# A change to a kernel

A Trainium2 kernel in Tile. Each change is traced through the code before it is run; then its result is given, and at the end why.

## The inputs

From the reference program:

~~~python
kernel_name = 'mk_conv_attn_hybrid_d4_conv_nchw256_a631f3'
~~~

The reference program's inputs, by name, type and shape:

~~~text
x: float32 [2, 256, 32, 32]
L0_conv_Wq: float32 [256, 256]
L0_conv_bq: float32 [256]
L0_conv_Wk: float32 [256, 256]
L0_conv_bk: float32 [256]
L0_conv_Wv: float32 [256, 256]
L0_conv_bv: float32 [256]
L0_conv_Wo: float32 [256, 256]
L0_conv_bo: float32 [256]
L1_conv_gn_w: float32 [256]
L1_conv_gn_b: float32 [256]
L1_conv_w_in: float32 [1536, 256]
L1_conv_w_out: float32 [256, 512]
L1_conv_b_out: float32 [256]
L2_attn_w_qkv: float32 [768, 256]
L2_attn_b_qkv: float32 [768]
L2_attn_rel_pos: float32 [8, 127]
L2_attn_w_out: float32 [256, 256]
L2_attn_b_out: float32 [256]
L2_ffn_Wr: float32 [256, 8]
L2_ffn_br: float32 [8]
L2_ffn_ln_g: float32 [8, 256]
L2_ffn_ln_b: float32 [8, 256]
L2_ffn_W1: float32 [8, 256, 1024]
L2_ffn_b1: float32 [8, 1024]
L2_ffn_W2: float32 [8, 1024, 256]
L2_ffn_b2: float32 [8, 256]
L3_attn_Wt: float32 [256, 32]
L3_attn_Wx: float32 [256, 32]
L3_attn_bh: float32 [32]
L3_attn_Wa: float32 [32, 1]
L3_attn_ba: float32 [1]
L3_ffn_gate_w: float32 [256, 8]
L3_ffn_gate_b: float32 [8]
L3_ffn_W1: float32 [8, 256, 512]
L3_ffn_b1: float32 [8, 512]
L3_ffn_W2: float32 [8, 512, 256]
L3_ffn_b2: float32 [8, 256]
~~~

## The kernel

This version passes the check below. Parts that the changes do not touch are left out, as marked.

~~~python
from contextlib import ExitStack
import numpy as np
import concourse.bacc as bacc
import concourse.bass as bass
import concourse.tile as tile
from concourse import mybir
from concourse._compat import with_exitstack
from concourse.bass_utils import run_bass_kernel_spmd
from concourse.masks import make_identity
F32 = mybir.dt.float32
BF16 = mybir.dt.bfloat16
I32 = mybir.dt.int32
# ... lines 13 to 15 left out
AX = mybir.AxisListType
PSUM = bass.MemoryType.PSUM
P = 128
B, C, N = 2, 256, 1024
T = B * N
NT = T // P
CC = C // P
CH = 512
NCH = T // CH
WIN = 64
SHIFT = WIN // 2
E = 8
MASKED = -1.0e30
SAFE = 50.0
# ... lines 30 to 32 left out
def broadcast(ap, shape):
    return ap.unsqueeze(len(shape) - 1).to_broadcast(shape)
class Stack:
    def __init__(self, ctx, tc, ins, out):
        self.tc, self.nc, self.ins, self.out = tc, tc.nc, ins, out
        nc = self.nc
        self.const = ctx.enter_context(tc.tile_pool(name="const", bufs=1))
        self.small = ctx.enter_context(tc.tile_pool(name="small", bufs=4))
        self.ident = self.const.tile([P, P], F32, name="ident")
        make_identity(nc, self.ident)
        self.ones = self.const.tile([P, P], F32, name="ones")
        nc.gpsimd.memset(self.ones, 1.0)
        self.halves = self.const.tile([P, P], BF16, name="halves")
        nc.gpsimd.memset(self.halves, 0.0)
# ... lines 47 to 52 stand in the diff
        if view is not None:
            src = src.rearrange(view, **kw)
        t = pool.tile(list(shape or src.shape), F32, name=f"sb_{name}")
        (engine or self.nc.sync).dma_start(out=t, in_=src)
        return t
    def load_row(self, pool, name):
        src = self.ins[name]
        t = pool.tile([P, src.shape[0]], F32, name=f"sb_{name}")
        self.nc.scalar.dma_start(out=t, in_=src.partition_broadcast(P))
        return t
    def rsqrt(self, var, eps):
        nc = self.nc
        n = var.shape[1]
        t = self.small.tile([P, n], F32, name="rs_t", tag=f"rs_t{n}")
        nc.vector.tensor_scalar(t, var, eps, None, ALU.add)
        nc.scalar.activation(t, t, AF.Sqrt)
        r = self.small.tile([P, n], F32, name="rs_r", tag=f"rs_r{n}")
        nc.vector.reciprocal(r, t)
        return r
    def layer_norm(self, dst, src, eps):
        nc = self.nc
        st = self.small.tile([P, NT, 6], F32, name="ln_st", bufs=2)
        mv = self.small.tile([P, NT, 2], F32, name="ln_mv", bufs=2)
# ... lines 76 to 79 left out
        for i in range(NT):
            nc.vector.tensor_scalar(
                dst[:, i, :], src[:, i, :], mv[:, i, 0:1], rs[:, i : i + 1], ALU.subtract, ALU.mult
            )
    def to_channels(self, dst, src, psum):
        nc = self.nc
        for g in range(NT // 4):
            for c in range(CC):
                ps = psum.tile([P, 4, P], F32, name="tr")
                for k in range(4):
                    nc.tensor.transpose(ps[:, k, :], src[:, 4 * g + k, c * P : (c + 1) * P], self.ident)
                to = dst[:, c, g * 4 * P : (g + 1) * 4 * P].rearrange("p (k t) -> p k t", k=4)
                if c % 2:
                    nc.scalar.copy(to, ps)
                else:
                    nc.vector.tensor_copy(to, ps)
    def attention(self, chunks, pools, group):
        nc = self.nc
        p_t, p_o, p_r, sb = pools
        steps = [(c, j) for c in chunks for j in range(c["n"])]
        weights = {}
        def score(n):
# ... lines 102 to 107 left out
            nc.scalar.activation(e, ps, AF.Exp)
# ... lines 109 to 117 left out
        def accumulate(n):
# ... lines 119 to 121 left out
            e = weights.pop(n)
# ... lines 123 to 131 left out
        def divide(c):
            ps = p_r.tile([P, CH], F32, name="ps_row")
            for r in range(2):
                nc.tensor.matmul(
                    ps[64 * r : 64 * r + 64, :], lhsT=self.ones[:, 0:64], rhs=c["sum"][:, r, :],
# ... lines 137 to 139 left out
            nc.vector.reciprocal(den, ps)
            nc.vector.tensor_tensor(c["o"](), c["po"], den, ALU.mult)
        todo = {}
        later = lambda at, *fs: todo.setdefault(at, []).extend(fs)
        at = 0
# ... lines 145 to 154 left out
        for g in range(-1, at + 2):
# ... lines 156 to 161 left out
            for f in todo.pop(g, []):
                f()
    def attention_pools(self, ctx, group):
        pool = lambda name, bufs: ctx.enter_context(self.tc.tile_pool(name=name, bufs=bufs, space=PSUM))
        sb = ctx.enter_context(self.tc.tile_pool(name="att_sb", bufs=2))
        n = (3, 1, 1) if group > 2 else (2, 2, 2)
        return *(pool(name, k) for name, k in zip(("p_t", "p_o", "p_r"), n)), sb
    def squares(self, sb, p_r, src, to):
        nc = self.nc
        n = src.shape[1]
        sq = sb.tile([P, n], BF16, name="sq", tag=f"sq{n}", bufs=2)
        nc.gpsimd.tensor_tensor(sq, src, src, ALU.mult)
        for j in range(n // CH):
            ps = p_r.tile([P, CH], F32, name="ps_row")
            nc.tensor.matmul(ps, lhsT=self.halves, rhs=sq[:, j * CH : (j + 1) * CH], start=True, stop=True)
            nc.vector.tensor_reduce(to[:, j : j + 1], ps, AX.X, ALU.max)
    def bound(self, p_r, qs, ks, at):
        nc = self.nc
        m = self.small.tile([P, 2], F32, name="bd_m")
        nc.vector.tensor_reduce(m[:, 0:1], qs, AX.X, ALU.max)
        nc.vector.tensor_reduce(m[:, 1:2], ks, AX.X, ALU.max)
        ps = p_r.tile([1, 2, P], F32, name="ps_bd", tag="ps_row")
        for r in range(2):
            nc.tensor.transpose(ps[:, r, :], m[:, r : r + 1], self.ident)
        one = self.small.tile([1, 2], F32, name="bd_one")
        nc.vector.tensor_reduce(one, ps, AX.X, ALU.max)
# ... lines 188 to 198 stand in the diff
            w = ctx.enter_context(tc.tile_pool(name="l0_w", bufs=1))
            big = ctx.enter_context(tc.tile_pool(name="l0_big", bufs=1))
            wq, wv = (self.load(w, n, "(c p) o -> p c o", p=P) for n in ("wq", "wv"))
            wk = w.tile([P, CC, 4, 2, 64], F32, name="sb_wk2")
            for c in range(CC):
                for r in range(2):
                    nc.scalar.dma_start(
                        out=wk[:, c, :, r, :],
                        in_=self.ins["wk"][c * P : (c + 1) * P].rearrange("p (h d) -> p h d", d=64),
                    )
            wo = self.load(w, "wo", "(c p) o -> p c o", p=P)
            bq, bk, bo = (self.load(w, n) for n in ("bq", "bk2", "bo"))
            bv = self.load_row(w, "bv")
# ... lines 212 to 214 left out
            with tc.tile_pool(name="l0_xn", bufs=1) as xp, tc.tile_pool(
                name="l0_ps", bufs=4, space=PSUM
            ) as psum:
                xn = self.group_norm0(xp, psum, xT)
                def project(to, weight, bias, scale, t):
                    ps = psum.tile([P, CH], F32, name="ps_qk", tag="ps_row")
                    for c in range(CC):
                        nc.tensor.matmul(
                            ps, lhsT=weight(c), rhs=xn[:, c, t * CH : (t + 1) * CH],
                            start=(c == 0), stop=(c == CC - 1),
                        )
                    nc.vector.tensor_scalar(to[:, t * CH : (t + 1) * CH], ps, bias, scale, ALU.add, ALU.mult)
                for t in range(NCH):
                    for h in range(4):
                        project(
# ... lines 230 to 232 left out
                    for o in range(CC):
                        project(
                            q[:, o, :], lambda c: wq[:, c, o * P : (o + 1) * P], bq[:, o : o + 1], 0.125, t
                        )
                    for i in range(t * CH // P, (t + 1) * CH // P):
                        ps = psum.tile([P, C], F32, name="ps_v", tag="ps_row")
# ... lines 239 to 250 left out
            qs = big.tile([P, CC * NCH], F32, name="qs")
            ks = big.tile([P, 4 * NCH], F32, name="ks")
# ... lines 253 to 262 left out
            def chunk(t, o):
                def prepare():
                    if o == 0:
                        outs[t] = sb.tile([P, CC, CH], F32, name="oT")
# ... lines 267 to 277 left out
            chunks = [chunk(t, o) for t in range(NCH) for o in range(CC)]
            chunks[0]["extras"] = [
                *(lambda o=o: self.squares(sb, p_r, q[:, o, :], qs[:, o * NCH : (o + 1) * NCH]) for o in range(CC)),
                *(lambda h=h: self.squares(sb, p_r, k[:, h, :], ks[:, h * NCH : (h + 1) * NCH]) for h in range(4)),
# ... lines 282 to 284 left out
    def group_norm0(self, xp, psum, xT):
# ... lines 286 to 305 left out
        mean, var = self.pool_stats(xp, psum, mv, lambda ps, r: nc.tensor.matmul(
# ... lines 307 to 339 left out
    def group_norm1(self, w, psum, xT):
        nc = self.nc
        whole = w.tile([P, P], F32, name="whole")
        nc.gpsimd.memset(whole, 1.0 / C)
# ... lines 344 to 351 left out
        def average(ps, rows):
            for o in range(CC):
                for c in range(CC):
                    nc.tensor.matmul(
                        ps[:, o * B : (o + 1) * B], lhsT=whole, rhs=rows[:, c * B : (c + 1) * B],
                        start=(c == 0), stop=(c == CC - 1),
                    )
        mean, var = self.pool_stats(w, psum, mv, average)
        return mean, self.rsqrt(var, 1e-5)
    def layer1(self, xT, w_in, w_out, gn_w, gn_b, b_out):
        tc, nc = self.tc, self.nc
        HEADS, HID = 8, 512
        PAIRS = HEADS // 2
        with ExitStack() as ctx:
            w = ctx.enter_context(tc.tile_pool(name="l1_w", bufs=1))
            big = ctx.enter_context(tc.tile_pool(name="l1_big", bufs=1))
            qk = ctx.enter_context(tc.tile_pool(name="l1_qk", bufs=3))
# ... lines 369 to 371 left out
            xn, v, oT, q, k = {}, {}, {}, {}, {}
            qs = w.tile([P, B * PAIRS * 2], F32, name="qs")
            ks = w.tile([P, B * PAIRS * 2], F32, name="ks")
            def image(b):
                xn[b] = big.tile([P, CC, N], F32, name="xn", bufs=2)
                for c in range(CC):
                    j = c * B + b
                    nc.vector.tensor_scalar(
                        xn[b][:, c, :], xT[:, c, b * N : (b + 1) * N],
                        mean[:, j : j + 1], rs[:, j : j + 1], ALU.subtract, ALU.mult,
                    )
                    nc.vector.tensor_scalar(
                        xn[b][:, c, :], xn[b][:, c, :], gn_w[:, c : c + 1], gn_b[:, c : c + 1],
                        ALU.mult, ALU.add,
                    )
                v[b] = big.tile([P, N // P, HID], F32, name="v", bufs=2)
                oT[b] = big.tile([P, PAIRS, N], F32, name="oT")
                for i in range(N // P):
# ... lines 390 to 395 left out
                    nc.scalar.copy(v[b][:, i, :], ps)
            def heads(b, pair):
                for part, to, scale, sums in ((0, q, 0.125, qs), (1, k, 1.0, ks)):
                    to[b, pair] = qk.tile([P, N], F32, name="qh" if part == 0 else "kh")
                    for t in range(N // CH):
# ... lines 401 to 407 left out
                        nc.scalar.activation(to[b, pair][:, t * CH : (t + 1) * CH], ps, AF.Copy, scale=scale)
# ... lines 409 to 412 left out
            def output(b):
                for t in range(N // CH):
                    for o in range(CC):
                        ps = p_r.tile([P, CH], F32, name="ps_row")
                        for c in range(PAIRS):
                            nc.tensor.matmul(
                                ps, lhsT=w_out[:, c, o * P : (o + 1) * P],
                                rhs=oT[b][:, c, t * CH : (t + 1) * CH],
# ... lines 421 to 423 left out
                        nc.vector.scalar_tensor_tensor(x, ps, b_out[:, o : o + 1], x, ALU.add, ALU.add)
            def chunk(b, pair, t):
# ... lines 426 to 435 left out
                cols = slice(t * CH, (t + 1) * CH)
                return {
                    "prepare": prepare,
                    "n": N // P,
                    "q": lambda: q[b, pair][:, cols],
                    "k": lambda j: [
                        k[b, pair][64 * r : 64 * r + 64, j * P : (j + 1) * P] for r in range(2)
                    ],
                    "v": lambda j: [v[b][:, j, (2 * pair + r) * 64 : (2 * pair + r + 1) * 64] for r in range(2)],
                    "o": lambda: oT[b][:, pair, cols],
                    "finish": finish,
                    "extras": [lambda: measure(b, pair)] if t == 0 else [],
                }
            self.attention(
                [chunk(b, p, t) for b in range(B) for p in range(PAIRS) for t in range(N // CH)], pools, 2
            )
# ... lines 452 to 567 stand in the diff
        ctx = ExitStack()
        tmp = ctx.enter_context(self.tc.tile_pool(name="dp_tmp", bufs=1))
        iota = lambda t, pattern, base, by: nc.gpsimd.iota(
            t, pattern=pattern, base=base, channel_multiplier=by, allow_small_or_imprecise_dtypes=True
        )
        self.iota_lo = tl("lo", [P, P])
        iota(self.iota_lo, [[1, P]], 0, 0)
        self.iota_hi = tl("hi", [P, HALVES])
        iota(self.iota_hi, [[1, HALVES]], 0, 0)
        self.iota_block = tl("block", [1, BLOCKS])
        iota(self.iota_block, [[1, BLOCKS]], 0, 0)
        self.partition = tl("partition", [P, 1])
        iota(self.partition, [[0, 1]], 0, 1)
        self.spare = tl("spare", [P, HALVES])
        iota(self.spare, [[P, HALVES]], P + 2 * T, 1)
        self.number = tl("number", [P, 2, NT])
        iota(self.number, [[NT, 2], [1, NT]], 1, 0)
        before = tmp.tile([P, P], F32, name="dp_before")
# ... lines 586 to 589 left out
        self.before = tl("before_bf", [P, P], BF16)
        nc.vector.tensor_copy(self.before, before)
        d = tmp.tile([P, P + E], I32, name="dp_d")
        iota(d, [[1, P + E]], 0, -1)
        low = tmp.tile([P, P + E], I32, name="dp_low")
        nc.vector.tensor_scalar(low, d, E - 1, None, ALU.bitwise_and)
        same = tmp.tile([P, P + E], F32, name="dp_same")
# ... lines 597 to 599 left out
        self.earlier = tl("earlier", [P, P + E], BF16)
        nc.vector.tensor_tensor(self.earlier, same, later, ALU.mult)
        self.ones_bf = tl("ones", [P, P], BF16)
        nc.vector.memset(self.ones_bf, 1.0)
        self.one_e = tl("one_e", [P, E])
        nc.vector.memset(self.one_e, 1.0)
        ctx.close()
    def route(self, pool, psum, uT, wr, br, normalise):
        nc = self.nc
        shape = [P, NT, E]
        tl = lambda name, s=shape: pool.tile(s, F32, name=name)
        ps = psum.tile(shape, F32, name="ps_router", tag="tr")
        for i in range(NT):
            for c in range(CC):
                nc.tensor.matmul(
                    ps[:, i, :], lhsT=uT[:, c, i * P : (i + 1) * P], rhs=wr[:, c, :],
                    start=(c == 0), stop=(c == CC - 1),
                )
        rank = tl("rank", [P, E])
# ... lines 619 to 621 left out
        over_tokens = lambda a: a.unsqueeze(1).to_broadcast(shape)
        one = tl("rt_one", [P, NT])
        lg, p, eq, h0, h1 = (tl(f"rt_{n}") for n in ("lg", "p", "eq", "h0", "h1"))
        top = tl("rt_top", [P, 2, NT])
        nc.vector.tensor_tensor(lg, ps, over_tokens(br), ALU.add)
        nc.vector.tensor_reduce(one, lg, AX.X, ALU.max)
        nc.vector.tensor_tensor(lg, lg, broadcast(one, shape), ALU.subtract)
        nc.scalar.activation(lg, lg, AF.Exp)
        nc.vector.tensor_reduce(one, lg, AX.X, ALU.add)
        nc.vector.reciprocal(one, one)
        nc.vector.tensor_tensor(p, lg, broadcast(one, shape), ALU.mult)
        left = p
        for k, hot in enumerate((h0, h1)):
            nc.vector.tensor_reduce(top[:, k, :], left, AX.X, ALU.max)
            nc.vector.tensor_tensor(eq, left, broadcast(top[:, k, :], shape), ALU.is_equal)
            nc.vector.tensor_tensor(eq, eq, over_tokens(rank), ALU.mult)
            nc.vector.tensor_reduce(one, eq, AX.X, ALU.max)
            nc.vector.tensor_tensor(hot, over_tokens(rank), broadcast(one, shape), ALU.is_equal)
            if hot is h0:
                nc.vector.scalar_tensor_tensor(lg, hot, -2.0, p, ALU.mult, ALU.add)
                left = lg
        if normalise:
            nc.vector.tensor_tensor(one, top[:, 0, :], top[:, 1, :], ALU.add)
            nc.vector.reciprocal(one, one)
            nc.vector.tensor_tensor(top, top, one.unsqueeze(1).to_broadcast([P, 2, NT]), ALU.mult)
        return (h0, h1), top
    def dispatch(self, pool, psum, hots):
        nc = self.nc
        tl = lambda name, shape, dtype=F32: pool.tile(shape, dtype, name=f"dp_{name}")
        W = NT * E
        flat = lambda a: a.rearrange("p i e -> p (i e)")
        chosen = tl("chosen", [P, W], BF16)
        nc.vector.tensor_tensor(chosen, flat(hots[0]), flat(hots[1]), ALU.add)
        ps = psum.tile([P, 1], F32, name="ps_count", tag="tr")
        nc.tensor.matmul(ps, lhsT=chosen, rhs=self.ones_bf[:, 0:1], start=True, stop=True)
        count = tl("count", [P, P], BF16)
        nc.vector.tensor_scalar(count, self.ones_bf, ps, None, ALU.mult)
        ps = psum.tile([P, W + E], F32, name="ps_place", tag="tr")
# ... lines 660 to 662 left out
        blocks = tl("blocks", [P, E], I32)
        nc.vector.tensor_scalar(blocks, ps[:, W:], float(BLOCK - 1), None, ALU.add)
        nc.vector.tensor_scalar(blocks, blocks, BLOCK.bit_length() - 1, None, ALU.arith_shift_right)
        number, end, base = (tl(n, [P, E]) for n in ("number", "end", "base"))
        nc.vector.tensor_copy(number, blocks)
        nc.vector.tensor_tensor_scan(end, self.one_e, number, 0.0, ALU.mult, ALU.add)
        nc.vector.tensor_tensor(base, end, number, ALU.subtract)
        nc.vector.tensor_scalar(base, base, float(BLOCK), 1.0, ALU.mult, ALU.add)
        shape = [P, NT, E]
        place = tl("place", shape)
        nc.vector.tensor_tensor(
            place, ps[:, 0:W].rearrange("p (i e) -> p i e", e=E), base.unsqueeze(1).to_broadcast(shape), ALU.add
        )
        slot = tl("slot", [P, 2, NT])
# ... lines 677 to 706 left out
        spare, row = tl("spare", [P, HALVES]), tl("row", [P, HALVES])
# ... lines 708 to 722 left out
    def experts(self, t, rows, slots, top, w1, w2, hid, scaled, finish=lambda g: None):
# ... lines 724 to 728 left out
        with ExitStack() as ctx:
            wp = ctx.enter_context(tc.tile_pool(name="ex_w", bufs=2))
            sb = ctx.enter_context(tc.tile_pool(name="ex_sb", bufs=2))
# ... lines 732 to 814 left out
    def additive_attention(self, t, u, uT):
        tc, nc = self.tc, self.nc
        U, R = 32, 4
        with ExitStack() as ctx:
            w = ctx.enter_context(tc.tile_pool(name="aa_w", bufs=1))
            sb = ctx.enter_context(tc.tile_pool(name="aa_sb", bufs=2))
# ... lines 821 to 832 left out
            J, M = 4, U // R
# ... lines 834 to 836 left out
            for r in range(R):
                rows = slice(r * U, (r + 1) * U)
# ... lines 839 to 843 left out
            with tc.tile_pool(name="aa_ps", bufs=2, space=PSUM) as psum:
                for g in range(NCH):
                    for n in ("wt", "wx"):
# ... lines 847 to 857 left out
                        for r in range(R):
                            rows = slice(r * U, (r + 1) * U)
# ... lines 860 to 864 left out
            p_t = ctx.enter_context(tc.tile_pool(name="aa_t", bufs=1, space=PSUM))
            p_v = ctx.enter_context(tc.tile_pool(name="aa_v", bufs=2, space=PSUM))
            def scores(i, between):
                keys = kT[:, (i // (N // P)) * N : (i // (N // P) + 1) * N]
                pe = p_e.tile([P, 2, CH], F32, name="ps_e")
                for m in range(M):
                    for j in range(J):
                        h = sb.tile([P, 2, CH], F32, name="th", bufs=6)
                        nc.scalar.activation(
                            h, keys.rearrange("p (a b) -> p a b", a=2), AF.Tanh,
                            bias=qb[:, i, j * M + m : j * M + m + 1],
                        )
                        for a in range(2):
                            nc.tensor.matmul(
                                pe[U * j : U * (j + 1), a, :], lhsT=pick[:, m, :], rhs=h[:, a, :],
                                start=(m == 0), stop=(m == M - 1),
                            )
                    if m == 0:
                        between()
                return pe
            def softmax(pe):
                m, nb, s, rec = (self.small.tile([P, 1], F32, name=f"aa_{n}") for n in ("m", "nb", "s", "rec"))
# ... lines 887 to 893 left out
            def values(i, p, rec):
                b = i // (N // P)
                pt = p_t.tile([P, N // P, P], F32, name="ps_pt")
                for j in range(N // P):
                    nc.tensor.transpose(pt[:, j, :], p[:, j * P : (j + 1) * P], self.ident)
                ptT = sb.tile([P, N // P, P], F32, name="ptT")
                nc.vector.tensor_copy(ptT, pt)
                av = p_v.tile([P, C], F32, name="ps_v")
                for j in range(N // P):
                    nc.tensor.matmul(
                        av, lhsT=ptT[:, j, :], rhs=u[:, b * (N // P) + j, :],
                        start=(j == 0), stop=(j == N // P - 1),
                    )
                nc.vector.scalar_tensor_tensor(t[:, i, :], av, rec, t[:, i, :], ALU.mult, ALU.add)
# ... lines 908 to 914 left out
    def run(self):
        tc, nc, ins = self.tc, self.nc, self.ins
        with ExitStack() as ctx:
            with tc.tile_pool(name="xT", bufs=1, side="right") as xp:
# ... lines 919 to 929 left out
                with tc.tile_pool(name="tok_ps", bufs=4, space=PSUM) as psum:
                    for i in range(NT):
                        ps = psum.tile([P, CC, P], F32, name="tr")
                        for c in range(CC):
                            nc.tensor.transpose(ps[:, c, :], xT[:, c, i * P : (i + 1) * P], self.ident)
                        to = t[:, i, :].rearrange("p (c d) -> p c d", c=CC)
# ... lines 936 to 939 left out
            tok2 = ctx.enter_context(tc.tile_pool(name="tok2", bufs=1))
            u = tok2.tile([P, NT, C], F32, name="u")
            uT = tok2.tile([P, CC, T], F32, name="uT")
            def norm(src=t, dst=u, dstT=uT):
                self.layer_norm(dst, src, 1e-5)
                with tc.tile_pool(name="norm_ps", bufs=3, space=PSUM) as psum:
# ... lines 946 to 948 left out
            def store(src):
                rows = tc.dram_tile([T, C], F32, name="rows")
# ... lines 951 to 958 left out
            with ExitStack() as l2:
# ... lines 960 to 962 left out
                with tc.tile_pool(name="rt_ps", bufs=1, space=PSUM) as psum:
                    hots, top = self.route(w, psum, uT, wr, br, True)
                    self.layer_norm(u, u, 1e-5)
                    rows = store(u)
# ... lines 967 to 971 left out
            with ExitStack() as l3:
# ... lines 973 to 975 left out
                rows = store(u)
                with tc.tile_pool(name="rt_ps", bufs=1, space=PSUM) as psum:
# ... lines 978 to 981 left out
                def finish(g):
                    b, at = g * CH // N, g * CH % N
                    for c in range(CC):
# ... lines 985 to 991 left out
                        to = self.out[b, c * P : (c + 1) * P, :]
# ... lines 993 to 997 left out
class General(Stack):
    def attention(self, chunks, pools):
        nc = self.nc
        p_s, p_t, p_o, p_r, sb = pools
# ... lines 1002 to 1057 left out
    def attention_pools(self, ctx):
        pool = lambda name, bufs: ctx.enter_context(self.tc.tile_pool(name=name, bufs=bufs, space=PSUM))
        sb = ctx.enter_context(self.tc.tile_pool(name="att_sb", bufs=2))
        return pool("p_s", 3), pool("p_t", 2), pool("p_o", 2), pool("p_r", 1), sb
    def layer0(self, xT):
        tc, nc = self.tc, self.nc
        with ExitStack() as ctx:
            w = ctx.enter_context(tc.tile_pool(name="l0_w", bufs=1))
            big = ctx.enter_context(tc.tile_pool(name="l0_big", bufs=1))
# ... lines 1067 to 1075 left out
            with tc.tile_pool(name="l0_xn", bufs=1) as xp, tc.tile_pool(
# ... lines 1077 to 1149 left out
            def chunk(t, h):
                def prepare():
                    if h == 0:
                        outs[t] = sb.tile([P, CC, CH], F32, name="oT")
# ... lines 1154 to 1162 left out
            self.attention([chunk(t, h) for t in range(NCH) for h in range(4)], pools)
    def layer1(self, xT, w_in, w_out, gn_w, gn_b, b_out):
        tc, nc = self.tc, self.nc
        HEADS, HID = 8, 512
        with ExitStack() as ctx:
            w = ctx.enter_context(tc.tile_pool(name="l1_w", bufs=1))
            big = ctx.enter_context(tc.tile_pool(name="l1_big", bufs=1))
            qk = ctx.enter_context(tc.tile_pool(name="l1_qk", bufs=3))
            whole = w.tile([P, P], F32, name="whole")
            nc.gpsimd.memset(whole, 1.0 / C)
# ... lines 1173 to 1182 left out
            def average(ps, rows):
                for o in range(CC):
                    for c in range(CC):
                        nc.tensor.matmul(
                            ps[:, o * B : (o + 1) * B], lhsT=whole, rhs=rows[:, c * B : (c + 1) * B],
# ... lines 1188 to 1191 left out
            xn, v, oT, q, k = {}, {}, {}, {}, {}
            def image(b):
                xn[b] = big.tile([P, CC, N], F32, name="xn", bufs=2)
                for c in range(CC):
                    j = c * B + b
                    nc.vector.tensor_scalar(
                        xn[b][:, c, :], xT[:, c, b * N : (b + 1) * N],
                        mean[:, j : j + 1], rs[:, j : j + 1], ALU.subtract, ALU.mult,
                    )
                    nc.vector.tensor_scalar(
                        xn[b][:, c, :], xn[b][:, c, :], gn_w[:, c : c + 1], gn_b[:, c : c + 1],
                        ALU.mult, ALU.add,
                    )
                v[b] = big.tile([P, N // P, HEADS, 128], F32, name="v", bufs=2)
                oT[b] = big.tile([P, HID // P, N], F32, name="oT")
                nc.gpsimd.memset(v[b][:, :, :, 64:128], 1.0)
                for i in range(N // P):
# ... lines 1209 to 1214 left out
                    nc.scalar.copy(v[b][:, i, :, 0:64], ps.rearrange("p (h d) -> p h d", d=64))
            def heads(b, pair):
                for part, to, scale in ((0, q, 0.125), (1, k, 1.0)):
                    for r in range(2):
                        to[b, 2 * pair + r] = qk.tile([65, N], F32, name="qh" if part == 0 else "kh")
                    for t in range(N // CH):
# ... lines 1221 to 1227 left out
                        for r in range(2):
                            nc.scalar.activation(
                                to[b, 2 * pair + r][0:64, t * CH : (t + 1) * CH],
# ... lines 1231 to 1234 left out
            def output(b):
                for t in range(N // CH):
                    for o in range(CC):
                        ps = p_r.tile([P, CH], F32, name="ps_row")
                        for c in range(HID // P):
                            nc.tensor.matmul(
                                ps, lhsT=w_out[:, c, o * P : (o + 1) * P],
                                rhs=oT[b][:, c, t * CH : (t + 1) * CH],
# ... lines 1243 to 1245 left out
                        nc.vector.scalar_tensor_tensor(x, ps, b_out[:, o : o + 1], x, ALU.add, ALU.add)
            def chunk(b, h, t):
# ... lines 1248 to 1251 left out
                        heads(b, h // 2)
                cols = slice(t * CH, (t + 1) * CH)
                return {
                    "prepare": prepare,
                    "q": lambda: q[b, h][:, cols],
                    "k": lambda: k[b, h],
                    "v": lambda i: v[b][:, i, h, :],
                    "o": lambda: oT[b][64 * (h % 2) : 64 * (h % 2) + 64, h // 2, cols],
                    "finish": lambda: output(b) if h == HEADS - 1 and t == N // CH - 1 else None,
                }
# ... lines 1262 to 1267 stand in the diff
    stack.run()
    with tc.If(stack.verdict() == 0):
        with ExitStack() as again:
            General(again, tc, ins, out).run()
def _columns(a):
    return np.asarray(a).reshape(-1, P).T
def _by_partition(a):
    return a.reshape(E, -1, P, a.shape[2]).transpose(0, 2, 1, 3).reshape(E, P, -1)
def _first(w1, *vectors):
    return np.concatenate([_by_partition(w1), *(_by_partition(v[:, :, None]) for v in vectors)], axis=2)
def _second(w2, b2):
    return np.concatenate([_by_partition(w2), np.repeat(b2[:, None, :], P, axis=1)], axis=2)
def _laid_out(i):
    a = {k: np.asarray(v) for k, v in i.items()}
    return {
        "x": a["x"].reshape(B, C, N),
# ... lines 1284 to 1288 left out
        "bk": _columns(a["L0_conv_bk"]),
        "bk2": np.tile(a["L0_conv_bk"].reshape(4, 1, 64), (1, 2, 1)).reshape(4, P).T,
        "bv": a["L0_conv_bv"],
        "bo": _columns(a["L0_conv_bo"]),
        "gn_w": _columns(a["L1_conv_gn_w"]),
        "gn_b": _columns(a["L1_conv_gn_b"]),
        "l1_w_in": a["L1_conv_w_in"].T,
        "l1_w_out": a["L1_conv_w_out"].T,
        "l1_b_out": _columns(a["L1_conv_b_out"]),
# ... lines 1298 to 1304 stand in the diff
        "br": a["L2_ffn_br"],
        "l2_w1": _first(a["L2_ffn_W1"], a["L2_ffn_b1"], a["L2_ffn_ln_g"], a["L2_ffn_ln_b"]),
        "l2_w2": _second(a["L2_ffn_W2"], a["L2_ffn_b2"]),
        "wt": a["L3_attn_Wt"],
        "wx": a["L3_attn_Wx"],
        "bh": a["L3_attn_bh"].reshape(-1, 1),
        "wa": a["L3_attn_Wa"],
        "ba": a["L3_attn_ba"],
        "gate_w": a["L3_ffn_gate_w"],
# ... lines 1314 to 1317 left out
def kernel(**inputs):
    nc = bacc.Bacc("TRN2", target_bir_lowering=False, num_devices=1)
    arrays, ins = {}, {}
    for name, a in _laid_out(inputs).items():
        a = np.ascontiguousarray(a)
        arrays[f"in_{name}"] = a
        ins[name] = nc.dram_tensor(
            f"in_{name}", a.shape, mybir.dt.from_np(a.dtype), kind="ExternalInput"
        ).ap()
    out = nc.dram_tensor("out", (B, C, N), F32, kind="ExternalOutput").ap()
    with tile.TileContext(nc) as tc:
        stack_kernel(tc, ins, out)
    r = run_bass_kernel_spmd(nc, [arrays], core_ids=[0])
    return r.results[0]["out"].reshape(B, C, 32, 32)
~~~

## The check

Each version is built for the chip and then run in the instruction-level simulator with its race detector on. The run must end, and the outputs must be finite and agree with the reference within bounds. A version can fail by a data race, a semaphore race, a deadlock, NaN or inf, wrong values, a read of memory that it has not written, or a refusal by the build. The simulator fills memory that was never written with NaN and refuses most reads of bytes that still belong to an earlier tile. Tile gives a tile its slot at its first write; tiles of one tag take their slots in the order in which the code first writes them, while other ready work may be reordered; a deadlock over slots is found when the kernel is built.

## Change 1, to the kernel above

~~~diff
--- before.py
+++ after.py
@@ -47,6 +47,7 @@
         for r in range(2):
             nc.gpsimd.memset(self.halves[64 * r : 64 * r + 64, 64 * r : 64 * r + 64], 1.0)
         self.bounds = self.const.tile([1, 2], F32, name="bounds")
+        self.extremes = self.const.tile([P, 2], F32, name="extremes")
         self.tables()
     def load(self, pool, name, view=None, shape=None, engine=None, **kw):
         src = self.ins[name]
@@ -188,11 +189,22 @@
         nc.vector.tensor_tensor(self.bounds[:, at : at + 1], one[:, 0:1], one[:, 1:2], ALU.mult)
     def verdict(self):
         nc = self.nc
-        ok = self.small.tile([1, 2], F32, name="vd_ok")
-        nc.vector.tensor_scalar(ok, self.bounds, SAFE * SAFE, None, ALU.is_le)
-        both = self.const.tile([1, 1], I32, name="vd_both")
-        nc.vector.tensor_tensor(both, ok[:, 0:1], ok[:, 1:2], ALU.mult)
-        return nc.values_load(both, min_val=0, max_val=1)
+        tl = lambda name, shape: self.small.tile(shape, F32, name=f"vd_{name}")
+        with self.tc.tile_pool(name="vd_ps", bufs=1, space=PSUM) as psum:
+            ps = psum.tile([1, 2, P], F32, name="ps_vd")
+            for r in range(2):
+                nc.tensor.transpose(ps[:, r, :], self.extremes[:, r : r + 1], self.ident)
+            most = tl("most", [1, 2])
+            nc.vector.tensor_reduce(most, ps, AX.X, ALU.max)
+        ok = tl("ok", [1, 4])
+        nc.vector.tensor_scalar(ok[:, 0:2], self.bounds, SAFE * SAFE, None, ALU.is_le)
+        nc.vector.tensor_scalar(ok[:, 2:3], most[:, 0:1], 2.0**40, None, ALU.is_le)
+        nc.vector.tensor_scalar(ok[:, 3:4], most[:, 1:2], -(2.0**-60), None, ALU.is_le)
+        both = tl("both", [1, 2])
+        nc.vector.tensor_tensor(both, ok[:, 0:2], ok[:, 2:4], ALU.mult)
+        verdict = self.const.tile([1, 1], I32, name="vd_verdict")
+        nc.vector.tensor_tensor(verdict, both[:, 0:1], both[:, 1:2], ALU.mult)
+        return nc.values_load(verdict, min_val=0, max_val=1)
     def layer0(self, xT):
         tc, nc = self.tc, self.nc
         with ExitStack() as ctx:
@@ -452,116 +464,124 @@
     def window_attention(self, t, u, uT):
         tc, nc = self.tc, self.nc
         H, D = 8, 32
+        Q = P // D
         with ExitStack() as ctx:
             w = ctx.enter_context(tc.tile_pool(name="wa_w", bufs=1))
             sb = ctx.enter_context(tc.tile_pool(name="wa_sb", bufs=2))
             psum = lambda name, bufs: ctx.enter_context(tc.tile_pool(name=name, bufs=bufs, space=PSUM))
-            p_mm, p_s, p_pt, p_av = psum("wa_mm", 2), psum("wa_s", 2), psum("wa_pt", 1), psum("wa_av", 2)
+            p_mm, p_s, p_av = psum("wa_mm", 2), psum("wa_s", 1), psum("wa_av", 1)
             w_qkv = self.load(w, "w_qkv", "(c p) o -> p c o", p=P)
             w_out = self.load(w, "wa_w_out", "(c p) o -> p c o", p=P)
             b_qk = self.load(w, "b_qk")
             b_v, b_out = self.load_row(w, "b_v"), self.load_row(w, "wa_b_out")
             rel = self.ins["rel_pos"]
             turned = w.tile([P, H, WIN], F32, name="turned")
-            bias = w.tile([P, H, WIN], F32, name="bias")
-            last = w.tile([P, H, WIN], F32, name="last")
+            bias = w.tile([P, Q, CC, WIN], F32, name="bias")
+            last = w.tile([P, Q, CC, WIN], F32, name="last")
             for r in range(2):
                 nc.sync.dma_start(
                     out=turned[WIN * r : WIN * (r + 1)],
                     in_=bass.AP(rel.tensor, rel.offset, [[1, WIN], [2 * WIN - 1, H], [1, WIN]]),
                 )
-            nc.vector.tensor_copy(bias, turned[:, :, ::-1])
+            for o in range(CC):
+                nc.vector.tensor_copy(bias[:, :, o, :], turned[:, o * Q : (o + 1) * Q, ::-1])
             nc.vector.tensor_copy(last, bias)
-            nc.vector.memset(last[WIN : WIN + SHIFT, :, SHIFT:WIN], MASKED)
-            nc.vector.memset(last[WIN + SHIFT : P, :, 0:SHIFT], MASKED)
-            probs = [w.tile([P, H, P], F32, name=f"probs{i}") for i in range(2)]
-            for p in probs:
-                nc.gpsimd.memset(p, 0.0)
-            q, k, v = {}, {}, {}
+            nc.vector.memset(last[WIN : WIN + SHIFT, :, :, SHIFT:WIN], MASKED)
+            nc.vector.memset(last[WIN + SHIFT : P, :, :, 0:SHIFT], MASKED)
+            inverse = w.tile([P, NT, 2, 2, WIN], F32, name="inverse")
+            q, k, v, e = {}, {}, {}, {}
             def project(g):
-                q[g] = sb.tile([D, H, CH], F32, name="qh")
-                k[g] = sb.tile([D, H, CH], F32, name="kh")
-                for o in range(2 * CC):
-                    ps = p_mm.tile([P, CH], F32, name="ps_mm")
+                for to, first, name in ((q, 0, "qh"), (k, CC, "kh")):
+                    to[g] = sb.tile([P, CC, CH], F32, name=name)
+                    for o in range(CC):
+                        ps = p_mm.tile([P, CH], F32, name="ps_mm")
+                        at = (first + o) * P
+                        for c in range(CC):
+                            nc.tensor.matmul(
+                                ps, lhsT=w_qkv[:, c, at : at + P], rhs=uT[:, c, g * CH : (g + 1) * CH],
+                                start=(c == 0), stop=(c == CC - 1),
+                            )
+                        bias_of = b_qk[:, first + o : first + o + 1]
+                        if o % 2:
+                            nc.scalar.activation(to[g][:, o, :], ps, AF.Identity, bias=bias_of)
+                        else:
+                            nc.vector.tensor_scalar(to[g][:, o, :], ps, bias_of, None, ALU.add)
+            def scores(g):
+                project(g)
+                for i in range(4 * g, 4 * g + 4):
+                    v[i] = sb.tile([P, C], F32, name="va", bufs=9)
+                    ps = p_mm.tile([P, C], F32, name="ps_mm")
                     for c in range(CC):
                         nc.tensor.matmul(
-                            ps, lhsT=w_qkv[:, c, o * P : (o + 1) * P], rhs=uT[:, c, g * CH : (g + 1) * CH],
+                            ps, lhsT=uT[:, c, i * P : (i + 1) * P], rhs=w_qkv[:, c, 2 * C :],
                             start=(c == 0), stop=(c == CC - 1),
                         )
-                    for r in range(4):
-                        to = (q if o < CC else k)[g][:, (o % CC) * 4 + r, :]
-                        rows = slice(D * r, D * (r + 1))
-                        if r % 2:
-                            nc.scalar.activation(to, ps[rows, :], AF.Identity, bias=b_qk[rows, o : o + 1])
-                        else:
-                            nc.vector.tensor_scalar(to, ps[rows, :], b_qk[rows, o : o + 1], None, ALU.add)
-            def scores(i):
-                g, at = i // 4, (i % 4) * P
-                if at == 0:
-                    project(g)
-                v[i] = sb.tile([P, H, D + 1], F32, name="va", bufs=4)
-                nc.gpsimd.memset(v[i][:, :, D : D + 1], 1.0)
+                    nc.vector.tensor_tensor(v[i], ps, b_v, ALU.add)
+                s = p_s.tile([P, Q, 4, CC, WIN], F32, name="ps_s")
+                for n in range(4):
+                    for o in range(CC):
+                        for r in range(2):
+                            cols = slice(n * P + WIN * r, n * P + WIN * (r + 1))
+                            for a in range(Q):
+                                rows = slice(D * a, D * (a + 1))
+                                nc.tensor.matmul(
+                                    s[WIN * r : WIN * (r + 1), a, n, o, :], lhsT=k[g][rows, o, cols],
+                                    rhs=q[g][rows, o, cols], start=True, stop=True,
+                                )
+                for n in range(4):
+                    i = 4 * g + n
+                    l = sb.tile([P, Q, CC, WIN], F32, name="l", bufs=9)
+                    of = last if (i + 1) % (N // P) == 0 else bias
+                    nc.vector.scalar_tensor_tensor(
+                        l, s[:, :, n], float(D) ** -0.5, of, ALU.mult, ALU.add
+                    )
+                    nc.scalar.activation(l, l, AF.Exp)
+                    e[i] = l
+            pairs = {}
+            def values(i):
+                if i % 2 == 0:
+                    pairs[0] = p_av.tile([P, 2, 2, 2, P], F32, name="ps_av")
+                av = pairs[0][:, :, i % 2]
+                l, va = e.pop(i), v.pop(i)
+                for o in range(CC):
+                    for a in range(Q):
+                        h = o * Q + a
+                        for r in range(2):
+                            rows = slice(WIN * r, WIN * (r + 1))
+                            nc.tensor.matmul(
+                                av[D * a : D * (a + 1), r, 0, WIN * o : WIN * (o + 1)],
+                                lhsT=va[rows, D * h : D * (h + 1)], rhs=l[rows, a, o, :], start=True, stop=True,
+                            )
+                for a in range(Q):
+                    for r in range(2):
+                        rows = slice(WIN * r, WIN * (r + 1))
+                        nc.tensor.matmul(
+                            av[D * a : D * (a + 1), r, 1, :], lhsT=self.ones[rows, 0:D],
+                            rhs=l[rows, a], start=True, stop=True,
+                        )
+                rec = inverse[:, i]
+                turn = lambda x: x.rearrange("p r (o q) -> p o r q", o=CC)
+                nc.vector.reciprocal(rec, turn(av[:, :, 1, :]))
+                oT = sb.tile([P, CC, 2, WIN], F32, name="oT")
+                nc.vector.tensor_tensor(oT, turn(av[:, :, 0, :]), rec, ALU.mult)
                 ps = p_mm.tile([P, C], F32, name="ps_mm")
                 for c in range(CC):
                     nc.tensor.matmul(
-                        ps, lhsT=uT[:, c, i * P : (i + 1) * P], rhs=w_qkv[:, c, 2 * C :],
+                        ps, lhsT=oT[:, c].rearrange("p r q -> p (r q)"), rhs=w_out[:, c, :],
                         start=(c == 0), stop=(c == CC - 1),
-                    )
-                nc.vector.tensor_tensor(
-                    v[i][:, :, 0:D], ps.rearrange("p (h d) -> p h d", d=D),
-                    b_v.rearrange("p (h d) -> p h d", d=D), ALU.add,
-                )
-                s = p_s.tile([P, H, WIN], F32, name="ps_s")
-                for h in range(H):
-                    for r in range(2):
-                        cols = slice(at + WIN * r, at + WIN * (r + 1))
-                        nc.tensor.matmul(
-                            s[WIN * r : WIN * (r + 1), h, :], lhsT=q[g][:, h, cols], rhs=k[g][:, h, cols],
-                            start=True, stop=True,
-                        )
-                l = sb.tile([P, H, WIN], F32, name="l")
-                nc.vector.scalar_tensor_tensor(
-                    l, s, float(D) ** -0.5, last if (i + 1) % (N // P) == 0 else bias, ALU.mult, ALU.add
-                )
-                m = self.small.tile([P, H], F32, name="wa_m")
-                nc.vector.tensor_reduce(m, l, AX.X, ALU.max)
-                nc.vector.tensor_tensor(l, l, broadcast(m, [P, H, WIN]), ALU.subtract)
-                for r in range(2):
-                    rows = slice(WIN * r, WIN * (r + 1))
-                    nc.scalar.activation(probs[i % 2][rows, :, rows], l[rows], AF.Exp)
-            def values(i):
-                pt = p_pt.tile([P, H, P], F32, name="ps_pt")
-                for h in range(H):
-                    nc.tensor.transpose(pt[:, h, :], probs[i % 2][:, h, :], self.ident)
-                ptT = sb.tile([P, H, P], F32, name="ptT")
-                nc.scalar.copy(ptT[:, 0 : H // 2], pt[:, 0 : H // 2])
-                nc.vector.tensor_copy(ptT[:, H // 2 :], pt[:, H // 2 :])
-                av = p_av.tile([P, H, D + 1], F32, name="ps_av")
-                for h in range(H):
-                    nc.tensor.matmul(av[:, h, :], lhsT=ptT[:, h, :], rhs=v[i][:, h, :], start=True, stop=True)
-                rec = self.small.tile([P, H], F32, name="wa_rec")
-                nc.vector.reciprocal(rec, av[:, :, D])
-                o = sb.tile([P, H, D], F32, name="o")
-                nc.vector.tensor_tensor(o, av[:, :, 0:D], broadcast(rec, [P, H, D]), ALU.mult)
-                o = o.rearrange("p h d -> p (h d)")
-                tr = p_mm.tile([P, CC, P], F32, name="ps_mm")
-                for c in range(CC):
-                    nc.tensor.transpose(tr[:, c, :], o[:, c * P : (c + 1) * P], self.ident)
-                oT = sb.tile([P, CC, P], F32, name="oT")
-                nc.scalar.copy(oT, tr)
-                ps = p_mm.tile([P, C], F32, name="ps_mm")
-                for c in range(CC):
-                    nc.tensor.matmul(
-                        ps, lhsT=oT[:, c, :], rhs=w_out[:, c, :], start=(c == 0), stop=(c == CC - 1)
                     )
                 y = sb.tile([P, C], F32, name="y")
                 nc.vector.tensor_tensor(y, ps, b_out, ALU.add)
                 nc.gpsimd.tensor_tensor(t[:, i, :], t[:, i, :], y, ALU.add)
             scores(0)
-            for i in range(NT):
-                if i + 1 < NT:
-                    scores(i + 1)
-                values(i)
+            for g in range(NCH):
+                if g + 1 < NCH:
+                    scores(g + 1)
+                for i in range(4 * g, 4 * g + 4):
+                    values(i)
+            every = inverse.rearrange("p i o r q -> p (i o r q)")
+            nc.vector.tensor_reduce(self.extremes[:, 0:1], every, AX.X, ALU.max)
+            nc.vector.tensor_reduce(self.extremes[:, 1:2], every, AX.X, ALU.min, negate=True)
     def tables(self):
         nc = self.nc
         tl = lambda name, shape, dtype=F32: self.const.tile(shape, dtype, name=f"dp_{name}")
@@ -1262,6 +1282,119 @@
             self.attention(
                 [chunk(b, h, t) for b in range(B) for h in range(HEADS) for t in range(N // CH)], pools
             )
+    def window_attention(self, t, u, uT):
+        tc, nc = self.tc, self.nc
+        H, D = 8, 32
+        with ExitStack() as ctx:
+            w = ctx.enter_context(tc.tile_pool(name="wa_w", bufs=1))
+            sb = ctx.enter_context(tc.tile_pool(name="wa_sb", bufs=2))
+            psum = lambda name, bufs: ctx.enter_context(tc.tile_pool(name=name, bufs=bufs, space=PSUM))
+            p_mm, p_s, p_pt, p_av = psum("wa_mm", 2), psum("wa_s", 2), psum("wa_pt", 1), psum("wa_av", 2)
+            w_qkv = self.load(w, "w_qkv", "(c p) o -> p c o", p=P)
+            w_out = self.load(w, "wa_w_out", "(c p) o -> p c o", p=P)
+            b_qk = self.load(w, "b_qk")
+            b_v, b_out = self.load_row(w, "b_v"), self.load_row(w, "wa_b_out")
+            rel = self.ins["rel_pos_forth"]
+            turned = w.tile([P, H, WIN], F32, name="turned")
+            bias = w.tile([P, H, WIN], F32, name="bias")
+            last = w.tile([P, H, WIN], F32, name="last")
+            for r in range(2):
+                nc.sync.dma_start(
+                    out=turned[WIN * r : WIN * (r + 1)],
+                    in_=bass.AP(rel.tensor, rel.offset, [[1, WIN], [2 * WIN - 1, H], [1, WIN]]),
+                )
+            nc.vector.tensor_copy(bias, turned[:, :, ::-1])
+            nc.vector.tensor_copy(last, bias)
+            nc.vector.memset(last[WIN : WIN + SHIFT, :, SHIFT:WIN], MASKED)
+            nc.vector.memset(last[WIN + SHIFT : P, :, 0:SHIFT], MASKED)
+            probs = [w.tile([P, H, P], F32, name=f"probs{i}") for i in range(2)]
+            for p in probs:
+                nc.gpsimd.memset(p, 0.0)
+            q, k, v = {}, {}, {}
+            def project(g):
+                q[g] = sb.tile([D, H, CH], F32, name="qh")
+                k[g] = sb.tile([D, H, CH], F32, name="kh")
+                for o in range(2 * CC):
+                    ps = p_mm.tile([P, CH], F32, name="ps_mm")
+                    for c in range(CC):
+                        nc.tensor.matmul(
+                            ps, lhsT=w_qkv[:, c, o * P : (o + 1) * P], rhs=uT[:, c, g * CH : (g + 1) * CH],
+                            start=(c == 0), stop=(c == CC - 1),
+                        )
+                    for r in range(4):
+                        to = (q if o < CC else k)[g][:, (o % CC) * 4 + r, :]
+                        rows = slice(D * r, D * (r + 1))
+                        if r % 2:
+                            nc.scalar.activation(to, ps[rows, :], AF.Identity, bias=b_qk[rows, o : o + 1])
+                        else:
+                            nc.vector.tensor_scalar(to, ps[rows, :], b_qk[rows, o : o + 1], None, ALU.add)
+            def scores(i):
+                g, at = i // 4, (i % 4) * P
+                if at == 0:
+                    project(g)
+                v[i] = sb.tile([P, H, D + 1], F32, name="va", bufs=4)
+                nc.gpsimd.memset(v[i][:, :, D : D + 1], 1.0)
+                ps = p_mm.tile([P, C], F32, name="ps_mm")
+                for c in range(CC):
+                    nc.tensor.matmul(
+                        ps, lhsT=uT[:, c, i * P : (i + 1) * P], rhs=w_qkv[:, c, 2 * C :],
+                        start=(c == 0), stop=(c == CC - 1),
+                    )
+                nc.vector.tensor_tensor(
+                    v[i][:, :, 0:D], ps.rearrange("p (h d) -> p h d", d=D),
+                    b_v.rearrange("p (h d) -> p h d", d=D), ALU.add,
+                )
+                s = p_s.tile([P, H, WIN], F32, name="ps_s")
+                for h in range(H):
+                    for r in range(2):
+                        cols = slice(at + WIN * r, at + WIN * (r + 1))
+                        nc.tensor.matmul(
+                            s[WIN * r : WIN * (r + 1), h, :], lhsT=q[g][:, h, cols], rhs=k[g][:, h, cols],
+                            start=True, stop=True,
+                        )
+                l = sb.tile([P, H, WIN], F32, name="l")
+                nc.vector.scalar_tensor_tensor(
+                    l, s, float(D) ** -0.5, last if (i + 1) % (N // P) == 0 else bias, ALU.mult, ALU.add
+                )
+                m = self.small.tile([P, H], F32, name="wa_m")
+                nc.vector.tensor_reduce(m, l, AX.X, ALU.max)
+                nc.vector.tensor_tensor(l, l, broadcast(m, [P, H, WIN]), ALU.subtract)
+                for r in range(2):
+                    rows = slice(WIN * r, WIN * (r + 1))
+                    nc.scalar.activation(probs[i % 2][rows, :, rows], l[rows], AF.Exp)
+            def values(i):
+                pt = p_pt.tile([P, H, P], F32, name="ps_pt")
+                for h in range(H):
+                    nc.tensor.transpose(pt[:, h, :], probs[i % 2][:, h, :], self.ident)
+                ptT = sb.tile([P, H, P], F32, name="ptT")
+                nc.scalar.copy(ptT[:, 0 : H // 2], pt[:, 0 : H // 2])
+                nc.vector.tensor_copy(ptT[:, H // 2 :], pt[:, H // 2 :])
+                av = p_av.tile([P, H, D + 1], F32, name="ps_av")
+                for h in range(H):
+                    nc.tensor.matmul(av[:, h, :], lhsT=ptT[:, h, :], rhs=v[i][:, h, :], start=True, stop=True)
+                rec = self.small.tile([P, H], F32, name="wa_rec")
+                nc.vector.reciprocal(rec, av[:, :, D])
+                o = sb.tile([P, H, D], F32, name="o")
+                nc.vector.tensor_tensor(o, av[:, :, 0:D], broadcast(rec, [P, H, D]), ALU.mult)
+                o = o.rearrange("p h d -> p (h d)")
+                tr = p_mm.tile([P, CC, P], F32, name="ps_mm")
+                for c in range(CC):
+                    nc.tensor.transpose(tr[:, c, :], o[:, c * P : (c + 1) * P], self.ident)
+                oT = sb.tile([P, CC, P], F32, name="oT")
+                nc.scalar.copy(oT, tr)
+                ps = p_mm.tile([P, C], F32, name="ps_mm")
+                for c in range(CC):
+                    nc.tensor.matmul(
+                        ps, lhsT=oT[:, c, :], rhs=w_out[:, c, :], start=(c == 0), stop=(c == CC - 1)
+                    )
+                y = sb.tile([P, C], F32, name="y")
+                nc.vector.tensor_tensor(y, ps, b_out, ALU.add)
+                nc.gpsimd.tensor_tensor(t[:, i, :], t[:, i, :], y, ALU.add)
+            scores(0)
+            for i in range(NT):
+                if i + 1 < NT:
+                    scores(i + 1)
+                values(i)
 @with_exitstack
 def stack_kernel(ctx: ExitStack, tc: tile.TileContext, ins, out):
     stack = Stack(ctx, tc, ins, out)
@@ -1298,7 +1431,8 @@
         "w_qkv": a["L2_attn_w_qkv"].T,
         "b_qk": _columns(a["L2_attn_b_qkv"][: 2 * C]),
         "b_v": a["L2_attn_b_qkv"][2 * C :],
-        "rel_pos": a["L2_attn_rel_pos"],
+        "rel_pos": a["L2_attn_rel_pos"][:, ::-1],
+        "rel_pos_forth": a["L2_attn_rel_pos"],
         "wa_w_out": a["L2_attn_w_out"].T,
         "wa_b_out": a["L2_attn_b_out"],
         "wr": a["L2_ffn_Wr"],
~~~

### Trace

1. The hunks, in order.
- `__init__`: adds const tile `extremes` [128, 2] fp32.
- `verdict`: adds PSUM pool `vd_ps`, two transposes of `extremes`, and range tests on `most`.
- `Stack.window_attention`: scores become transposed (keys on partitions) and the max subtraction goes. `q`, `k` are [128, 2, 512]; `ps_s` is [128, 4, 4, 2, 64]; `ps_av` is [128, 2, 2, 2, 128]; `va` and `l` get `bufs=9`; `inverse` is new and feeds `extremes`.
- `General.window_attention`: the old body, reading `rel_pos_forth`.
- `_laid_out`: `rel_pos` is reversed on axis 1; the old array becomes `rel_pos_forth`.

2. Do the PSUM pools fit? The Trainium skill, PSUM — Partial Sum Buffer, gives 8 banks of 2 KiB per partition. `ps_mm` is at most 512 fp32: 1 bank, times 2. `ps_s` is 4·4·2·64 = 2048 fp32 = 8 KiB, 4 banks, one buffer. `ps_av` is 2·2·2·128 = 1024 fp32 = 4 KiB, 2 banks, one buffer. The sum is 2 + 4 + 2 = 8, exactly full. General keeps the old 2 + 2 + 2 + 2. Whether the caller holds another PSUM pool stands in left-out lines; the old total was also 8.

3. Do row tiles collide in the scores? The same PSUM page states that TensorE writes from different row tiles into one bank and quadrant collide. `lhsT=k[g][rows, o, cols]` has K = 32 from partition 32a, so a = 0..3 are four row tiles. The output `s[..., a, n, o, :]` has a stride of 4·2·64 = 512 fp32 for `a`, so head slot a owns bank a. For n = 0, o = 0 the four writes go to byte 0 of banks 0 to 3; for n = 3, o = 1 to fp32 448..511 of each. Each bank receives one row tile only. All are `start=True, stop=True`, so cleared written-bits harm no sum.

4. The same question for `av`. `pairs[0][:, :, i % 2]` leaves [128, r, kind, 128], and `r` has a stride of 2·2·128 = 512 fp32. Rows 0..63 (r = 0) write bank 0 and rows 64..127 write bank 1. Outputs start at partition 32a with M = 32, the column tiles. The numerator of i = 0 fills fp32 0..127 (o = 0, 1), its sum 128..255; i = 1 fills 256..511. The loops over o, a, r cover every element that `reciprocal` and the multiply then read. Reads for i even and matmuls for i odd share banks inside one tile, a pair of engines that Tile serialises.

5. Can the projection's row tile meet these? `ps_mm` matmuls use K = 128 and write to their own pool's banks, never to `ps_s` or `ps_av`.

6. Do the slots suffice? `scores(0)` and `scores(1)` write 8 `va` and 8 `l` tiles before `values(0)`; both tags have 9. At g = 1, `values(0..3)` stand earlier in the code, so `scores(2)` finds 4 live plus 4 new. At g = 3 no scores are issued. `qh`, `kh` die inside `scores`. The single `ps_s` slot is released by the four `scalar_tensor_tensor` reads, which need `l` slots 5 to 8 for g = 1, all free. `ps_av` is renewed at even i after its readers at i − 1. No cycle forms.

7. SBUF per partition in the new body: `w_qkv` 6 KiB, `w_out` 2, rows 2, `turned`, `bias`, `last` 6, `inverse` 16·256·4 = 16 KiB, `qh`/`kh` 2·2·4 = 16, `va` 9, `l` 9·2 = 18, `oT` and `y` 4; about 79 KiB. The old body held 64 KiB in `qh`/`kh` alone, plus `probs` 8, `va` about 4, `l` 4, `ptT` 8, others about 22. The new total is smaller.

8. Head indexing. Channel chunk o, rows 32a, is head o·4 + a. `bias[:, :, o, :]` takes `turned[:, o*Q:(o+1)*Q]`, so `bias[p, a, o]` is head 4o + a. `s[:, :, n]` is [128, a, o, 64], the shape of `l` and `of`. `va[rows, D*h : D*(h+1)]` uses `h = o * Q + a`. For o = 1, a = 3: h = 7, columns 224..255, output partitions 96..127, contracted with `w_out[:, 1]` rows 224..255. These agree. `b_qk[:, first + o]` gives columns 0, 1 for q and 2, 3 for k, with `at` = 0, 128, 256, 384.

9. Is the relative bias transposed correctly? The stride `2 * WIN - 1` = 127 per head implies rows of 127. `turned[p, h, j]` = rel[h, p + j], and after `::-1` the bias at (p, j) is rel[h, p + 63 − j]. Formerly p was the query: rel[q − k + 63]. Now p is the key, j the query, and the array is reversed: rev[x] = rel[126 − x], so rel[126 − k − 63 + q] = rel[q − k + 63]. For q = 0, k = 63 both give index 0. `np.ascontiguousarray` materialises the reversal. The reversal is on the 127 axis if the array is [H, 127], which the DMA's strides indicate.

10. The mask. It covers partitions 64..95 by columns 32..63 and partitions 96..127 by columns 0..31; swapping key and query maps the set onto itself. It applies at i = 7 and 15 as before. Exp of −1e30 gives 0, and each query keeps 32 unmasked keys, so the sums stay positive.

11. The division. `lhsT=self.ones[rows, 0:D]`, `rhs=l[rows, a]` ([64, o, q], 128 columns) sum over keys and repeat the sum on partitions 32a..32a+31. `turn` reorders both halves to [p, o, r, q], matching `inverse[:, i]` and `oT`. `oT[:, c]` as "(r q)" gives tokens 64r + q of tile i as output partitions. Each VectorE instruction has one PSUM input. GpSimd touches only `t` and `y` in SBUF.

12. Overflow without the max? Inputs come from `uT`, scaled by 32^−0.5; the weights' magnitudes are not printed. With normalised activations scores lie far below 88, so `l` is finite. That is an expectation, not a printed fact.

13. `extremes` is written by the two reduces over all 16 slices of `inverse`, each written by `values(i)`, before `verdict` reads it after `stack.run()`. Column 1 holds −min; the test −min ≤ −2^−60 means the smallest reciprocal is at least 2^−60. The transposes [128, 1] to [1, 128] have the form used in `bound`. `General(again, ...)` allocates its own `extremes` and never touches it; an unwritten tile takes no slot, and how the builder treats it is unknown. `negate=True` with `ALU.min` is likewise new in the printed code; the Trainium skill does not say.

14. Weighing. No certain fault was found. The riskiest access is the concurrent row-tiled writes into one `ps_s` tile, closed by `p_s.tile([P, Q, 4, CC, WIN])`, which gives each `a` a bank, and by the `r` axis leading `ps_av`. Remaining risks are a builder refusal (row tile at partition 96, the unused tile, `negate`) or a flagged bank conflict. The forecast is a pass.

Verdict before the run: it passes the check (chance of passing: 72 in 100).

### Result

The version passed the check. It also gave the right result on a Trainium2 chip.

## Why change 1 passed

A near version failed with a data race:

~~~text
PsumBankConflict: PSUM bank conflict (core 0): PE WRITE(ps_s_6571) and the earlier PE WRITE(ps_s_6571) both use PSUM bank 2, partitions 0-31, and nothing orders them: the earlier instruction is PE instruction #3033 and engine PE is only synchronized with PE instructions through #3028. PSUM collision: two Tensor Engine matmuls from different row tiles (stationary operands at SBUF partitions 0 and 32, tiling mode 32x64) write the same PSUM bank quadrant (partitions 0-63 and 0-63) without ordering. The PE array runs different row tiles of one tiling mode concurrently; on trn2 this is NRT error 1004 (PSUM_COLLISION) at 4 or more fp32 columns per matmul and silently wrong sums at 1-2 columns.
[cut]
~~~

From that version to this one (the hunks that bear on the fault; 5 others are left out):

~~~diff
--- before.py
+++ after.py
@@ -470,5 +470,5 @@
             sb = ctx.enter_context(tc.tile_pool(name="wa_sb", bufs=2))
             psum = lambda name, bufs: ctx.enter_context(tc.tile_pool(name=name, bufs=bufs, space=PSUM))
-            p_mm, p_s, p_av = psum("wa_mm", 2), psum("wa_s", 2), psum("wa_av", 2)
+            p_mm, p_s, p_av = psum("wa_mm", 2), psum("wa_s", 1), psum("wa_av", 1)
             w_qkv = self.load(w, "w_qkv", "(c p) o -> p c o", p=P)
             w_out = self.load(w, "wa_w_out", "(c p) o -> p c o", p=P)
@@ -506,34 +507,40 @@
                         else:
                             nc.vector.tensor_scalar(to[g][:, o, :], ps, bias_of, None, ALU.add)
-            def scores(i):
-                g, at = i // 4, (i % 4) * P
-                if at == 0:
-                    project(g)
-                v[i] = sb.tile([P, C], F32, name="va", bufs=4)
-                ps = p_mm.tile([P, C], F32, name="ps_mm")
-                for c in range(CC):
-                    nc.tensor.matmul(
-                        ps, lhsT=uT[:, c, i * P : (i + 1) * P], rhs=w_qkv[:, c, 2 * C :],
-                        start=(c == 0), stop=(c == CC - 1),
-                    )
-                nc.vector.tensor_tensor(v[i], ps, b_v, ALU.add)
-                s = p_s.tile([P, H, WIN], F32, name="ps_s")
-                for o in range(CC):
-                    for a in range(Q):
-                        rows = slice(D * a, D * (a + 1))
+            def scores(g):
+                project(g)
+                for i in range(4 * g, 4 * g + 4):
+                    v[i] = sb.tile([P, C], F32, name="va", bufs=9)
+                    ps = p_mm.tile([P, C], F32, name="ps_mm")
+                    for c in range(CC):
+                        nc.tensor.matmul(
+                            ps, lhsT=uT[:, c, i * P : (i + 1) * P], rhs=w_qkv[:, c, 2 * C :],
+                            start=(c == 0), stop=(c == CC - 1),
+                        )
+                    nc.vector.tensor_tensor(v[i], ps, b_v, ALU.add)
+                s = p_s.tile([P, Q, 4, CC, WIN], F32, name="ps_s")
+                for n in range(4):
+                    for o in range(CC):
                         for r in range(2):
-                            cols = slice(at + WIN * r, at + WIN * (r + 1))
-                            nc.tensor.matmul(
-                                s[WIN * r : WIN * (r + 1), o * Q + a, :], lhsT=k[g][rows, o, cols],
-                                rhs=q[g][rows, o, cols], start=True, stop=True,
-                            )
-                l = sb.tile([P, H, WIN], F32, name="l", bufs=3)
-                nc.vector.scalar_tensor_tensor(
-                    l, s, float(D) ** -0.5, last if (i + 1) % (N // P) == 0 else bias, ALU.mult, ALU.add
-                )
-                nc.scalar.activation(l, l, AF.Exp)
-                e[i] = l
+                            cols = slice(n * P + WIN * r, n * P + WIN * (r + 1))
+                            for a in range(Q):
+                                rows = slice(D * a, D * (a + 1))
+                                nc.tensor.matmul(
+                                    s[WIN * r : WIN * (r + 1), a, n, o, :], lhsT=k[g][rows, o, cols],
+                                    rhs=q[g][rows, o, cols], start=True, stop=True,
+                                )
+                for n in range(4):
+                    i = 4 * g + n
+                    l = sb.tile([P, Q, CC, WIN], F32, name="l", bufs=9)
+                    of = last if (i + 1) % (N // P) == 0 else bias
+                    nc.vector.scalar_tensor_tensor(
+                        l, s[:, :, n], float(D) ** -0.5, of, ALU.mult, ALU.add
+                    )
+                    nc.scalar.activation(l, l, AF.Exp)
+                    e[i] = l
+            pairs = {}
             def values(i):
-                av = p_av.tile([P, 2, 4, P], F32, name="ps_av")
+                if i % 2 == 0:
+                    pairs[0] = p_av.tile([P, 2, 2, 2, P], F32, name="ps_av")
+                av = pairs[0][:, :, i % 2]
                 l, va = e.pop(i), v.pop(i)
                 for o in range(CC):
~~~

The weakest place was the score matmuls. With `lhsT=k[g][rows, o, cols]` and `rows = slice(D * a, D * (a + 1))`, K is 32 and a = 0..3 are four row tiles at partitions 0, 32, 64 and 96. The Trainium skill, PSUM — Partial Sum Buffer, states that different row tiles may not write one bank and quadrant at once, and the message says the same.

The near version wrote `s[WIN * r : WIN * (r + 1), o * Q + a, :]` into `p_s.tile([P, H, WIN])`: 8·64 = 512 fp32, one bank for all four tiles. The message names stationary operands at partitions 0 and 32 writing partitions 0-63 of bank 2 of `ps_s_6571`, which is a = 0 and a = 1 at r = 0. At 64 columns the message gives error 1004 on trn2 (not run).

`p_s.tile([P, Q, 4, CC, WIN])` prevents this: `a` strides 4·2·64 = 512 fp32, one bank per row tile. The tile takes four banks, so `psum("wa_s", 1)` and `psum("wa_av", 1)` hold the total at 2 + 4 + 2 = 8. In `ps_av`, `r` strides 2·2·128 = 512 fp32, a bank for each 64-row tile. The earlier kernel's one-bank `ps_s` was safe because its `q` and `k` were `[D, H, CH]`, all starting at partition 0.

The trace in hindsight. Step 3 decided it: the 512 fp32 stride of `a` closes the collision the near version met, and step 4 closes it for `r`. Step 7's "others about 22" holds: that group in the old body is `w_qkv` 6, `w_out` 2, rows 2, `turned`, `bias`, `last` 6, and `o`, `oT`, `y` 6, which is 22. Step 2 rested on left-out lines, step 9 on an inferred [H, 127] shape, step 12 on a guess. The run settles that the build accepts the row tile at partition 96, `negate=True` and the unwritten `extremes` of `General`.

To carry over. When a change makes matmul operands start at different 32-partition offsets with K below 128, compute the stride of that index in the PSUM output tile. Unless something orders their writes, each row tile of one tiling mode needs its own bank or quadrant, and the pools must then be recounted against 8 banks.
